# A change to a kernel

A Trainium2 kernel in raw Bass. Each change is traced through the code before it is run; then its result is given, and at the end why.

## The inputs

From the reference program:

~~~python
kernel_name = 'mk_decoder_preln_d1_seqx_r4_2f26c4'
~~~

The reference program's inputs, by name, type and shape:

~~~text
x: float32 [1, 2048, 256]
ctx_1024: float32 [1, 1601, 256]
L0_attn_W_qkv: float32 [256, 768]
L0_attn_b_qkv: float32 [768]
L0_attn_ln_w: float32 [256]
L0_attn_ln_b: float32 [256]
L0_xattn_Wq: float32 [256, 256]
L0_xattn_bq: float32 [256]
L0_xattn_Wk: float32 [256, 256]
L0_xattn_bk: float32 [256]
L0_xattn_Wv: float32 [256, 256]
L0_xattn_bv: float32 [256]
L0_xattn_Wo: float32 [256, 256]
L0_xattn_bo: float32 [256]
L0_ffn_Wq: float32 [256, 256]
L0_ffn_bq: float32 [256]
L0_ffn_Wk: float32 [256, 256]
L0_ffn_bk: float32 [256]
L0_ffn_Wv: float32 [256, 256]
L0_ffn_bv: float32 [256]
L0_ffn_Wo: float32 [256, 256]
L0_ffn_bo: float32 [256]
L0_ffn_router_w: float32 [256, 1]
L0_ffn_router_b: float32 [1]
L0_ffn_W1: float32 [4, 256, 1024]
L0_ffn_b1: float32 [4, 1024]
L0_ffn_W2: float32 [4, 1024, 256]
L0_ffn_b2: float32 [4, 256]
L0_ffn_ln1_g: float32 [256]
L0_ffn_ln1_b: float32 [256]
L0_ffn_ln2_g: float32 [256]
L0_ffn_ln2_b: float32 [256]
~~~

## The kernel

This version passes the check below. Parts that the changes do not touch are left out, as marked.

~~~python
import concourse.bass as bass
from concourse import mybir
from contextlib import ExitStack
def decoder_layer_kernel(nc, io, out):
    fp32, fp16, i32 = mybir.dt.float32, mybir.dt.float16, mybir.dt.int32
    ALU = mybir.AluOpType
    ACT = mybir.ActivationFunctionType
    AX = mybir.AxisListType
    P = 128
    T, C = io["x"].shape[1:]
    S_CTX = io["ctx_1024"].shape[1]
    NT = T // P
    KC = C // P
    GRP = 4
    NG = NT // GRP
    QG = GRP * P
# ... lines 17 to 19 left out
    H, D = 16, C // 16
    SLOT = 64
    MROW = 3 * D
    NCT = -(-S_CTX // P)
    CTX_LAST = S_CTX - (NCT - 1) * P
    ctx = ExitStack()
    with ctx:
# ... lines 27 to 30 left out
        x_sb = sb("x_sb", [P, NT, C])
        src_sb = sb("src_sb", [P, NT, C])
        k_op = sb("k_op", [P, H // 2, T], fp16)
        v_aug = sb("v_aug", [P, NT, H, 2 * D])
        q_arena = sb("q_arena", [P, NT * H * SLOT // 2])
        attn_tok = sb("attn_tok", [P, NT, C])
        p_arena = sb("p_arena", [P, 4 * 1024])
        w_xq = sb("w_xq", [P, KC, C])
        w_xkv = sb("w_xkv", [P, KC, 2 * C])
        w_xo = sb("w_xo", [P, KC, C])
        w_fqkv = sb("w_fqkv", [P, KC, 3 * C])
        w_fo = sb("w_fo", [P, KC, C])
        ROWS = ["xattn_bq", "xattn_bk", "xattn_bv", "xattn_bo", "ffn_bq", "ffn_bk", "ffn_bv", "ffn_bo",
                "ffn_router_w", "ffn_ln1_g", "ffn_ln1_b", "ffn_ln2_g", "ffn_ln2_b"]
        rows = sb("rows", [P, len(ROWS), C])
        def row(name, n=1):
            i = ROWS.index(name)
            return rows[:, i:i + n, :].rearrange("p n c -> p (n c)")
        ident = sb("ident", [P, P])
        ident16 = sb("ident16", [P, P], fp16)
        band_mask = sb("band_mask", [P, 2 * P])
        stat6 = sb("stat6", [P, 4, 6])
# ... lines 53 to 55 left out
        E, F = io["L0_ffn_W1"].shape[0], io["L0_ffn_W1"].shape[2]
# ... lines 57 to 60 left out
        def carve(arena, at, *shape):
            n = 1
            for k in shape:
                n *= k
            v = arena[:, at:at + n]
            if len(shape) == 2:
                v = v.rearrange("p (a b) -> p a b", b=shape[1])
            if len(shape) == 3:
                v = v.rearrange("p (a b c) -> p a b c", b=shape[1], c=shape[2])
            return v
        q_op = q_arena[:, :].bitcast(fp16).rearrange("p (a t) -> p a t", a=H // 2)
        q_tok = sb("q_tok", [P, 2, H, SLOT], fp16)
# ... lines 73 to 80 left out
        xin = carve(p_arena, 0, 2, C)
        xT = carve(p_arena, 512, 2, KC, P)
        s_pair = [ctx.enter_context(nc.psum_tensor(f"s_pair{i}", [P, 1024], fp32)) for i in range(2)]
        singles = [ctx.enter_context(nc.psum_tensor(f"bank{i}", [P, 512], fp32)) for i in range(4, 8)]
        def bank(i):
            return s_pair[i // 2][:, (i % 2) * 512:(i % 2 + 1) * 512] if i < 4 else singles[i - 4][:, :]
# ... lines 87 to 92 left out
        def ticks(eng, n, depth, tick, head=GRP, unroll=GRP):
            loops = (n - head) // unroll
            for t in range(head):
                tick(t, t % unroll)
            with eng.Fori(head // unroll, head // unroll + loops) as g:
                for r in range(unroll):
                    tick(g * unroll + r, r)
            for t in range(head + loops * unroll, n + depth):
                tick(t, t % unroll)
        def tile_at(t, stage, n):
            if isinstance(t, int) and not 0 <= t - stage < n:
                return None
            return t - stage
        def some(t, least=1):
            return not isinstance(t, int) or t >= least
        block = ctx.enter_context(nc.Block())
        def norm_aggr(dve, ring, steps):
            dve.bn_aggr(mean_var[:, ring, :], stat6[:, ring, :]).then_inc(steps, 1)
        def norm_root(act, ring, steps, count, roots):
            act.wait_ge(steps, count + 2)
            act.activation(rstd[:, ring:ring + 1], mean_var[:, ring, 1:2], ACT.Sqrt, bias=eps_col[:, :]).then_inc(roots, 1)
        def norm_apply(dve, i, ring, source, dest, steps, count, roots):
            dve.wait_ge(roots, i + 1)
            dve.reciprocal(rstd[:, ring:ring + 1], rstd[:, ring:ring + 1]).then_inc(steps, 1)
            dve.wait_ge(steps, count + 3)
            dve.tensor_scalar(dest, source, mean_var[:, ring, 0:1], rstd[:, ring:ring + 1],
                              ALU.subtract, ALU.mult).then_inc(steps, 1)
        def band_tensor(pe):
# ... lines 121 to 123 left out
            def tick(t, r):
# ... lines 125 to 164 left out
        def band_scalar(act):
            act.wait_ge(s["const"], 1)
            def tick(t, r):
                if (i := tile_at(t, 3, NT)) is not None:
                    norm_root(act, 2 + (r - 3) % 2, s["band_out"], 5 * i, s["band_root"])
                if (i := tile_at(t, 0, NT)) is not None:
                    norm_root(act, r % 2, s["band_ln"], 4 * i, s["band_ln_root"])
                    act.wait_ge(s["band_xT_ps"], i + 1)
                    if some(i - 1):
                        act.wait_ge(s["band_qkv_ps"], i - 1)
                    act.activation(xT[:, r % 2, :, :], bank(r % 2)[:, 0:C].rearrange("p (k t) -> p k t", k=KC),
                                   ACT.Copy).then_inc(s["band_xT"], 1)
            ticks(act, NT, 3, tick)
        def band_vector(dve):
# ... lines 179 to 181 left out
            def tick(t, r):
# ... lines 183 to 227 left out
        def band_gpsimd(pool):
            pool.wait_ge(s["ld_band"], 16 * 5)
            def tick(t, r):
                if (i := tile_at(t, 1, NT)) is not None:
                    pool.wait_ge(s["band_ln"], 4 * i + 4)
                    pool.tensor_tensor(x_sb[:, i, :], x_sb[:, i, :], band_rows[:, 2, :], ALU.add).then_inc(s["band_xb"], 1)
            ticks(pool, NT, 1, tick)
        def weights_tensor(pe):
# ... lines 236 to 238 left out
            for w in range(4):
                for k in range(KC):
                    for o in range(KC):
                        last = pe.transpose(bank(w)[:, k * C + o * P:k * C + (o + 1) * P],
                                            w_xraw[:, w, o, k * P:(k + 1) * P], ident[:, :])
                last.then_inc(s["xw_ps"], 1)
        def weights_scalar(act):
            for w, dest in enumerate((w_xq[:, :, :], w_xkv[:, :, 0:C], w_xkv[:, :, C:2 * C], w_xo[:, :, :])):
# ... lines 247 to 461 stand in the diff
        nm_T = sb("nm_T", [P, 2, GRP, 32], fp16)
        o_sb = sb("o_sb", [P, QG])
        rden = sb("rden", [P, GRP * 4])
# ... lines 465 to 472 stand in the diff
                self.starts = [min(i * self.width, keys - self.width) for i in range(4)]
                self.s = {n: ctx.enter_context(nc.semaphore(f"{name}_{n}")) for n in (
                    "m_ready", "m_free", "nm", "nm_T", "q_max", "score", "exp", "pv", "o_sb", "recip")}
                self.item_slot, self.result_slot, at = {n: n for n in range(ITEMS + LEAD)}, {}, ITEMS + LEAD
# ... lines 477 to 489 left out
            def items_at(self, b, kt):
                parts = self.parts_at(b, kt)
# ... lines 492 to 497 left out
            def heads_at(self, b, kt):
                halves = [self.item(p // 2)[0] % 2 for p in self.parts_at(b, kt)][:4]
                if sorted(halves) != [0, 0, 1, 1]:
                    halves = [1, 1, 0, 0]
                free = {0: [0, 2], 1: [1, 3]}
                return tuple(free[1 - h].pop(0) for h in halves)
        def attention_tensor(pe, at):
            z = at.s
            def maximum(n, part):
                b, (a, c, qt), slot = n // ITEMS, at.item(n), at.item_slot[n]
                if part == 0 and slot >= 2:
                    pe.wait_ge(z["m_free"], slot - 1)
                rows, pair, at_q = slice(SLOT * (a % 2), SLOT * (a % 2) + MROW), b % 4 * 2 + a // 2, b // 4 * QG + qt * P
                k0 = at.starts[2 * c + part]
                last = pe.matmul(m_tile[slot % 2][:, part * 512:part * 512 + at.width], q_op[rows, pair, at_q:at_q + P],
                                 k_op[rows, pair, k0:k0 + at.width], start=True, stop=True, tile_position=(SLOT * (a % 2), 0))
                if part == 1:
                    last.then_inc(z["m_ready"], 1)
            def score(b, kt, i):
# ... lines 517 to 521 left out
                rows, pair = slice(SLOT * (a % 2), SLOT * (a % 2) + MROW + 1), b % 4 * 2 + a // 2
                pe.matmul(score_bank[k % 3][0:m, :], k_op[rows, pair, kt * P:kt * P + m], q_op[rows, pair, b // 4 * QG:(b // 4 + 1) * QG],
                          start=True, stop=True, tile_position=(SLOT * (a % 2), 0)).then_inc(z["score"], 1)
            def sums(unit, half):
                b, kt = unit // at.n, unit % at.n
                m, low, width = at.tiles[kt][1], half * QG // at.halves, QG // at.halves
# ... lines 528 to 530 left out
                for i, a in enumerate(at.heads_at(b, kt)):
                    last = pe.matmul(o_bank[32 * a:32 * a + 32, low:low + width], v_aug[0:m, kt, b % 4 * 4 + a, :],
                                     at.prob(4 * unit + i)[0:m, low:low + width], start=kt == 0 and half == 0, stop=kt == at.n - 1 and half == at.halves - 1,
                                     tile_position=(0, 32 * a))
                last.then_inc(z["pv"], 1)
            def turn_sums(b):
                slot = at.result_slot[b]
                pe.wait_ge(z["m_free"], slot - 1)
                pe.wait_ge(z["o_sb"], b + 1)
# ... lines 540 to 547 stand in the diff
                    for i in range(4):
                        score(b, kt, i)
                        if i < len(parts):
                            maximum(parts[i] // 2, parts[i] % 2)
                        if i == 1 and at.halves == 2 and unit >= 1:
# ... lines 553 to 582 left out
        def attention_vector(dve, at):
            z = at.s
            def maximum(n):
                b, (a, c, qt), slot = n // ITEMS, at.item(n), at.item_slot[n]
                dve.wait_ge(z["m_ready"], slot + 1)
                dve.tensor_reduce(nm_part[:, b % 2, qt, a, c:c + 1],
                                  m_tile[slot % 2][:, :].rearrange("p (h k) -> p h k", h=2)[:, :, 0:at.width],
                                  AX.XY, ALU.max, negate=True).then_inc(z["m_free"], 1)
                if n % ITEMS == ITEMS - 1:
                    dve.wait_ge(z["m_free"], slot + 1)
                    dve.tensor_reduce(nm[:, b % 2, :, 0:4], nm_part[:, b % 2, :, :, :], AX.X, ALU.min).then_inc(z["nm"], 1)
                    dve.wait_ge(z["nm"], b + 1)
                    if b >= 2:
                        dve.wait_ge(z["q_max"], 16 * 16 * (b - 1))
                    dve.transpose(nm_T[:, b % 2, :, :].rearrange("p q r -> p (q r)"),
                                  nm[:, b % 2, :, :].rearrange("p q r -> p (q r)")).then_inc(z["nm_T"], 1)
# ... lines 599 to 619 left out
        def attention_sync(sp, at):
            z = at.s
            for b in range(BLOCKS):
                sp.wait_ge(z["nm_T"], b + 1)
                for a in range(4):
                    for qt in range(GRP):
# ... lines 626 to 636 stand in the diff
            def tick(t, r):
                if (i := tile_at(t, 0, NT)) is not None:
                    if some(i - 1):
                        pool.wait_ge(post["post_aT_ps"], i - 1)
                    pool.tensor_copy(at_in[:, r % 2, :], attn_tok[:, i, :]).then_inc(post["post_at"], 1)
                if (i := tile_at(t, 3, NT)) is not None:
                    pool.wait_ge(post["post_norm"], i + 1)
                    if some(i - 1):
                        pool.wait_ge(post["post_key"], i - 1)
                    pool.tensor_tensor(product[:, (r - 3) % 2, :], src_sb[:, i, :], row("ffn_router_w"), ALU.mult).then_inc(post["post_product"], 1)
            ticks(pool, NT, 3, tick, HEAD, 2)
        def post_tensor(pe):
            z = post
            def tick(t, r):
# ... lines 651 to 665 left out
        def post_scalar(act):
            z = post
            def tick(t, r):
# ... lines 669 to 683 left out
        def post_vector(dve):
            z = post
            def tick(t, r):
# ... lines 687 to 731 left out
        cut = [1024 + NT]
# ... lines 733 to 741 left out
        place = small(E, NT)
        counts, full, first = small(E), small(E, NT), small(E)
        tiles_of, place_f = small(E), small(NT)
        after, slot_f = small(NS, E), small(NS)
        slot_expert = small(NS).bitcast(i32)
        dest, place_in, place_tile = (small(NT).bitcast(i32) for _ in range(3))
# ... lines 748 to 761 left out
        def moe_sync(sp):
# ... lines 763 to 766 left out
            sp.dma_start(w2_sb.rearrange("p (e c n) -> p e c n", e=E, c=FC),
                         io["L0_ffn_W2"].rearrange("e (c p) n -> p e c n", p=P)).then_inc(z["moe_weights"], 16)
            sp.dma_start(b2_rows, io["L0_ffn_b2"].rearrange("e n -> (e n)").partition_broadcast(P)).then_inc(z["moe_weights"], 16)
            for g in range(NG):
                sp.wait_ge(post["post_norm"], GRP * (g + 1))
                sp.dma_start(by_tile(x_rows)[:, GRP * g:GRP * (g + 1), :], src_sb[:, GRP * g:GRP * (g + 1), :]).then_inc(z["moe_rows_stored"], 16)
            sp.wait_ge(z["moe_stored0"], 16 * (NS - NS // 2))
            sp.wait_ge(z["moe_stored1"], 16 * (NS // 2))
        def moe_constants(pool):
# ... lines 776 to 778 left out
            pool.memset(before_token, 1.0).then_inc(z["moe_consts"], 1)
            pool.memset(ones, 1.0).then_inc(z["moe_consts"], 1)
# ... lines 781 to 787 stand in the diff
            z = moe
            pool.wait_ge(z["moe_rows_stored"], 16 * (1 + NG))
# ... lines 790 to 809 left out
        def moe_tensor(pe):
# ... lines 811 to 824 left out
            def tick(t, r):
# ... lines 826 to 854 left out
        def moe_scalar(act):
# ... lines 856 to 859 left out
            def tick(t, r):
                if (i := tile_at(t, 1, NS)) is not None:
                    e = act.value_load(slot_expert[0:1, bass.ds(i, 1)], min_val=0, max_val=E - 1)
                if (i := tile_at(t, 2, NS)) is not None:
                    q = (r - 2) % 2
                    act.wait_ge(z["moe_b1"], i + 1)
                    for c in range(FC):
                        if c % 4 == 0:
                            act.wait_ge(z["moe_h_ps"], FC * i + c + 4)
                        act.activation(hidden[:, q, c, :], bank(2 * q + c // 4)[:, (c % 4) * P:(c % 4 + 1) * P], ACT.Relu,
                                       bias=b1_use[:, c:c + 1]).then_inc(z["moe_relu"], 1)
# ... lines 871 to 882 left out
        def moe_vector(dve):
# ... lines 884 to 960 left out
            def tick(t, r):
# ... lines 962 to 997 left out
        def _(sp):
# ... lines 999 to 1004 left out
            sp.dma_start(band_rows[:, 2, :], io["L0_attn_ln_b"].partition_broadcast(P)).then_inc(s["ld_band"], 16)
            sp.dma_start(x_sb[:, GRP:NT, :], x_view[:, GRP:NT, :]).then_inc(s["ld_x"], 16)
            for w, n in enumerate(("Wq", "Wk", "Wv", "Wo")):
                sp.dma_start(w_xraw[:, w, :, :], io["L0_xattn_" + n].rearrange("(o p) i -> p o i", p=P)).then_inc(s["ld_xw"], 16)
            for n in ROWS:
                v = io["L0_" + n]
                v = v.rearrange("c o -> (c o)") if len(v.shape) == 2 else v
                sp.dma_start(row(n), v.partition_broadcast(P)).then_inc(s["ld_rows"], 16)
            sp.dma_start(b1_col[:, :, :], io["L0_ffn_b1"].rearrange("e (c p) -> p e c", p=P),
                         allow_slow_non_contiguous=True).then_inc(s["ld_small"], 16)
            sp.dma_start(router_bias[:, :], io["L0_ffn_router_b"].partition_broadcast(P)).then_inc(s["ld_small"], 16)
            for w, n in enumerate(("Wq", "Wk", "Wv")):
# ... lines 1017 to 1023 stand in the diff
            moe_sync(sp)
        @block.gpsimd
        def _(pool):
            pool.memset(eps_col[:, :], EPS).then_inc(s["const"], 1)
            pool.memset(ident[:, :], 0.0).then_inc(s["const_zero"], 1)
            pool.memset(ident16[:, :], 0.0).then_inc(s["const_zero"], 1)
# ... lines 1030 to 1039 left out
            pool.memset(v_aug[:, :, :, D:2 * D], 0.0).then_inc(s["v_const"], 1)
            pool.wait_ge(s["v_const"], 1)
            pool.memset(v_aug[:, :, :, D:D + 1], 1.0).then_inc(s["v_const"], 1)
            for q in range(2):
                pool.memset(k_tok[:, q, :, MROW:SLOT], 0.0).then_inc(s["k_const"], 1)
            pool.wait_ge(s["k_const"], 2)
            for q in range(2):
                pool.memset(k_tok[:, q, :, MROW:MROW + 1], 1.0).then_inc(s["k_const"], 1)
# ... lines 1048 to 1060 stand in the diff
        @block.tensor
        def _(pe):
            band_tensor(pe)
            weights_tensor(pe)
            pe.wait_ge(s["band_st"], NT)
            pe.wait_ge(s["band_out"], 5 * NT)
# ... lines 1067 to 1083 stand in the diff
            moe_tensor(pe)
        @block.scalar
# ... lines 1086 to 1095 stand in the diff
        @block.vector
        def _(dve):
# ... lines 1098 to 1107 stand in the diff
_NAMES = ["x", "ctx_1024"] + ["L0_attn_" + n for n in ("W_qkv", "b_qkv", "ln_w", "ln_b")] + \
    ["L0_xattn_" + n for n in ("Wq", "bq", "Wk", "bk", "Wv", "bv", "Wo", "bo")] + \
    ["L0_ffn_" + n for n in ("Wq", "bq", "Wk", "bk", "Wv", "bv", "Wo", "bo", "router_w", "router_b",
                             "W1", "b1", "W2", "b2", "ln1_g", "ln1_b", "ln2_g", "ln2_b")]
def kernel(**inputs):
# ... lines 1113 to 1117 left out
    arrays, io = {}, {}
    for name in _NAMES:
        a = _np.ascontiguousarray(inputs[name])
        arrays[f"in_{name}"] = a
        io[name] = nc.dram_tensor(f"in_{name}", a.shape, _mybir.dt.from_np(a.dtype), kind="ExternalInput").ap()
# ... lines 1123 to 1127 left out
~~~

## The check

Each version is built for the chip and then run in the instruction-level simulator with its race detector on. The run must end, and the outputs must be finite and agree with the reference within bounds. A version can fail by a data race, a semaphore race, a deadlock, NaN or inf, wrong values, a read of memory that it has not written, or a refusal by the build. The simulator fills memory that was never written with NaN and refuses most reads of bytes that still belong to an earlier tile.

## Change 1, to the kernel above

~~~diff
--- before.py
+++ after.py
@@ -247,215 +247,291 @@
                 act.wait_ge(s["xw_ps"], w + 1)
                 act.activation(dest, bank(w).rearrange("p (k n) -> p k n", k=KC), ACT.Copy).then_inc(s["xw"], 1)
         HEAD = 6
+        ITEMS = 32
+        LEAD = 12
         qk32 = carve(p_arena, 1024, 2, 2 * C)
         k_tok = carve(p_arena, 2048, 2, H * SLOT // 2)
         k_tok = k_tok.rearrange("p a b -> p (a b)").bitcast(fp16).rearrange("p (a h s) -> p a h s", h=H, s=SLOT)
-        at_in = carve(p_arena, 3072, 2, C)
+        beside_in = carve(p_arena, 3072, 2, C)
         aT = carve(p_arena, 3584, 2, KC, P)
+        def half(i, r):
+            return i // 2 if isinstance(i, int) else (i - r % 2) // 2
+        def turned_rows(arena):
+            return arena[:, :, :].rearrange("p i (k t) -> p i k t", k=KC)
+        def by_head(v):
+            return v.rearrange("p (h d) -> p h d", h=H)
         class Stage:
-            def __init__(self, name, tiles, weights, width, bias, has_q, has_kv, front=None, loaded=None, beside=False):
-                self.name, self.tiles, self.weights, self.width = name, tiles, weights, width
-                self.bias, self.has_q, self.has_kv, self.front, self.loaded = bias, has_q, has_kv, front, loaded
+            def __init__(self, name, tiles, kept_T, k=None, q=None, front=None, loaded=None, beside=False):
+                self.name, self.tiles, self.k, self.q, self.front, self.loaded = name, tiles, k, q, front, loaded
                 self.f = 1 if front else 0
-                self.s = {n: ctx.enter_context(nc.semaphore(f"{name}_{n}")) for n in (
-                    "in0", "in1", "ln", "root", "xT_ps", "xT", "proj", "sum", "v", "hi", "split", "copy", "kT", "kop", "qT", "qop",
-                    "at", "aT_ps", "aT", "o_ps", "kept", "res", "res_bias")}
-                self.xin, self.xT = (at_in, aT) if beside else (xin, xT)
-                self.qk = qk32[:, :, C:2 * C] if beside else qk32
-                self.xT_bank, self.proj_banks = (0, (1, 5)) if beside else (2, (3, 4))
-            def rows(self, t):
-                return CTX_LAST if self.loaded and isinstance(t, int) and t == NCT - 1 else P
+                self.kept_T = turned_rows(kept_T)
+                names = ["xT_ps", "xT"] + (["in0", "in1"] if loaded else ["ln", "root"])
+                names += ["aT_ps", "aT", "o_ps", "kept", "res", "res_bias"] if front else []
+                names += ["k_proj", "k_sum", "k_hi", "k_lo", "k_dup", "kT", "kop"] if k else []
+                names += ["q_proj", "q_sum", "q_hi", "q_lo", "q_dup", "qT", "qop"] if q else []
+                self.s = {n: ctx.enter_context(nc.semaphore(f"{name}_{n}")) for n in names}
+                self.xin, self.xT_bank, self.q_bank = (beside_in, 0, 1) if beside else (xin, 2, 5)
+            def rows(self, i):
+                return CTX_LAST if self.loaded and i == NCT - 1 else P
+            def tile(self, t, stage):
+                return t - stage if 0 <= t - stage < self.tiles else None
+            def q_tile(self, t, stage):
+                return t - stage if self.q and 0 <= t - stage < GRP else None
         def stage_tensor(pe, st):
-            z, f, n = st.s, st.f, st.tiles
-            def tick(t, r):
-                if (i := tile_at(t, f + 2, n)) is not None:
-                    q, m = (r - f - 2) % 2, st.rows(i)
+            z, f = st.s, st.f
+            def tick(t):
+                if st.k and (i := st.tile(t, f + 2)) is not None:
                     pe.wait_ge(z["xT"], i + 1)
-                    if some(i - 1):
-                        pe.wait_ge(z["split"], i - 1)
-                    for at in range(0, st.width, 512):
-                        w = min(512, st.width - at)
-                        dest = bank(st.proj_banks[q] if at == 0 else 5)[0:m, 0:w]
-                        if at and some(i):
-                            pe.wait_ge(z["v"], i)
-                        for k in range(KC):
-                            last = pe.matmul(dest, st.xT[:, q, k, 0:m], st.weights[:, k, at:at + w],
-                                             start=k == 0, stop=k == KC - 1)
-                    last.then_inc(z["proj"], 1)
-                if (i := tile_at(t, f + 1, n)) is not None:
-                    q, m = (r - f - 1) % 2, st.rows(i)
+                    if i >= 2:
+                        pe.wait_ge(z["k_sum"], i - 1)
+                    m = st.rows(i)
+                    for k in range(KC):
+                        last = pe.matmul(bank(3 + i % 2)[0:m, 0:C], st.kept_T[:, i, k, 0:m], st.k[0][:, k, :], start=k == 0, stop=k == KC - 1)
+                    last.then_inc(z["k_proj"], 1)
+                if (i := st.q_tile(t, f + 2)) is not None:
+                    pe.wait_ge(z["xT"], i + 1)
+                    if i:
+                        pe.wait_ge(z["q_sum"], i)
+                    for k in range(KC):
+                        last = pe.matmul(bank(st.q_bank)[:, 0:C], st.kept_T[:, i, k, :], st.q[0][:, k, :], start=k == 0, stop=k == KC - 1)
+                    last.then_inc(z["q_proj"], 1)
+                if (i := st.tile(t, f + 1)) is not None:
+                    m = st.rows(i)
                     if st.loaded:
-                        pe.wait_ge(z[f"in{q}"], 16 * half(i, r - f - 1) + 16)
+                        pe.wait_ge(z[f"in{i % 2}"], 16 * (i // 2) + 16)
                     else:
                         pe.wait_ge(z["ln"], 4 * i + 4)
-                    if some(i):
+                    if i:
                         pe.wait_ge(z["xT"], i)
                     for k in range(KC):
-                        last = pe.transpose(bank(st.xT_bank)[:, k * P:k * P + m], st.xin[0:m, q, k * P:(k + 1) * P], ident[0:m, 0:m])
+                        last = pe.transpose(bank(st.xT_bank)[:, k * P:k * P + m], st.xin[0:m, i % 2, k * P:(k + 1) * P], ident[0:m, 0:m])
                     last.then_inc(z["xT_ps"], 1)
-                if st.front and (i := tile_at(t, 1, n)) is not None:
+                if st.front and (i := st.tile(t, 1)) is not None:
                     pe.wait_ge(z["aT"], i + 1)
-                    if some(i):
+                    if i:
                         pe.wait_ge(z["res"], i)
                     for k in range(KC):
-                        last = pe.matmul(bank(1)[:, 0:C], aT[:, (r - 1) % 2, k, :], st.front[:, k, :],
-                                         start=k == 0, stop=k == KC - 1)
+                        last = pe.matmul(bank(1)[:, 0:C], aT[:, i % 2, k, :], st.front[:, k, :], start=k == 0, stop=k == KC - 1)
                     last.then_inc(z["o_ps"], 1)
-                if st.front and (i := tile_at(t, 0, n)) is not None:
-                    pe.wait_ge(z["at"], i + 1)
-                    if some(i):
+                if st.front and (i := st.tile(t, 0)) is not None:
+                    if i:
                         pe.wait_ge(z["aT"], i)
                     for k in range(KC):
-                        last = pe.transpose(bank(0)[:, k * P:(k + 1) * P], at_in[:, r % 2, k * P:(k + 1) * P], ident[:, :])
+                        last = pe.transpose(bank(0)[:, k * P:(k + 1) * P], attn_tok[:, i, k * P:(k + 1) * P], ident[:, :])
                     last.then_inc(z["aT_ps"], 1)
-                if st.has_kv and (i := tile_at(t, f + 3, n)) is not None:
-                    q, m = (r - f - 3) % 2, st.rows(i)
-                    pe.wait_ge(z["split"], i + 1)
-                    pe.wait_ge(z["copy"], i + 1)
-                    if some(i):
+                if st.k and (i := st.tile(t, f + 3)) is not None:
+                    m = st.rows(i)
+                    pe.wait_ge(z["k_lo"], i + 1)
+                    pe.wait_ge(z["k_dup"], i + 1)
+                    if i:
                         pe.wait_ge(z["kop"], i)
                     for pair in range(H // 2):
                         last = pe.transpose(bank(6).bitcast(fp16)[:, pair * P:pair * P + m],
-                                            k_tok[0:m, q, 2 * pair:2 * pair + 2, :].rearrange("p h s -> p (h s)"),
+                                            k_tok[0:m, i % 2, 2 * pair:2 * pair + 2, :].rearrange("p h s -> p (h s)"),
                                             ident16[0:m, 0:m])
                     last.then_inc(z["kT"], 1)
-                if st.has_q and (i := tile_at(t, f + 3, n)) is not None:
-                    q = (r - f - 3) % 2
-                    pe.wait_ge(z["split"], i + 1)
-                    pe.wait_ge(z["copy"], i + 1)
-                    if some(i):
+                if (i := st.q_tile(t, f + 3)) is not None:
+                    pe.wait_ge(z["q_lo"], i + 1)
+                    pe.wait_ge(z["q_dup"], i + 1)
+                    if i:
                         pe.wait_ge(z["qop"], i)
                     for pair in range(H // 2):
                         last = pe.transpose(bank(7).bitcast(fp16)[:, pair * P:(pair + 1) * P],
-                                            q_tok[:, q, 2 * pair:2 * pair + 2, :].rearrange("p h s -> p (h s)"), ident16[:, :])
+                                            q_tok[:, i % 2, 2 * pair:2 * pair + 2, :].rearrange("p h s -> p (h s)"), ident16[:, :])
                     last.then_inc(z["qT"], 1)
             return tick
         def stage_scalar(act, st):
-            z, f, n = st.s, st.f, st.tiles
-            def tick(t, r):
-                if (i := tile_at(t, f + 1, n)) is not None:
-                    q, m = (r - f - 1) % 2, st.rows(i)
+            z, f = st.s, st.f
+            def tick(t):
+                if (i := st.tile(t, f + 1)) is not None:
+                    m = st.rows(i)
                     act.wait_ge(z["xT_ps"], i + 1)
-                    if some(i - 1):
-                        act.wait_ge(z["proj"], i - 1)
-                    act.activation(st.xT[:, q, :, 0:m], bank(st.xT_bank)[:, 0:C].rearrange("p (k t) -> p k t", k=KC)[:, :, 0:m],
+                    act.activation(st.kept_T[:, i, :, 0:m], bank(st.xT_bank)[:, 0:C].rearrange("p (k t) -> p k t", k=KC)[:, :, 0:m],
                                    ACT.Copy).then_inc(z["xT"], 1)
-                if st.front and (i := tile_at(t, 0, n)) is not None:
+                if st.front and (i := st.tile(t, 0)) is not None:
                     act.wait_ge(z["aT_ps"], i + 1)
-                    if some(i - 1):
+                    if i >= 2:
                         act.wait_ge(z["o_ps"], i - 1)
-                    act.activation(aT[:, r % 2, :, :], bank(0)[:, 0:C].rearrange("p (k t) -> p k t", k=KC),
+                    act.activation(aT[:, i % 2, :, :], bank(0)[:, 0:C].rearrange("p (k t) -> p k t", k=KC),
                                    ACT.Copy).then_inc(z["aT"], 1)
-                if (i := tile_at(t, f + 2, n)) is not None:
-                    q, m = (r - f - 2) % 2, st.rows(i)
-                    act.wait_ge(z["hi"], i + 1)
-                    if st.has_q:
-                        last = act.activation(q_tok[0:m, q, :, D:2 * D], q_tok[0:m, q, :, 0:D], ACT.Copy)
-                    if st.has_kv:
-                        last = act.activation(k_tok[0:m, q, :, 2 * D:3 * D], k_tok[0:m, q, :, 0:D], ACT.Copy)
-                    last.then_inc(z["copy"], 1)
-                if not st.loaded and (i := tile_at(t, f, n)) is not None:
-                    norm_root(act, (r - f) % 2, z["ln"], 4 * i, z["root"])
-                if st.has_kv and (i := tile_at(t, f + 3, n)) is not None:
+                if st.k and (i := st.tile(t, f + 2)) is not None:
+                    m = st.rows(i)
+                    act.wait_ge(z["k_hi"], i + 1)
+                    act.activation(k_tok[0:m, i % 2, :, 2 * D:3 * D], k_tok[0:m, i % 2, :, 0:D], ACT.Copy).then_inc(z["k_dup"], 1)
+                if (i := st.q_tile(t, f + 2)) is not None:
+                    act.wait_ge(z["q_hi"], i + 1)
+                    act.activation(q_tok[:, i % 2, :, D:2 * D], q_tok[:, i % 2, :, 0:D], ACT.Copy).then_inc(z["q_dup"], 1)
+                if not st.loaded and (i := st.tile(t, f)) is not None:
+                    norm_root(act, i % 2, z["ln"], 4 * i, z["root"])
+                if st.k and (i := st.tile(t, f + 3)) is not None:
                     m = st.rows(i)
                     act.wait_ge(z["kT"], i + 1)
-                    act.activation(k_op[:, :, bass.ds(i * P, m)],
-                                   bank(6).bitcast(fp16).rearrange("p (h t) -> p h t", t=P)[:, :, 0:m],
+                    act.activation(k_op[:, :, i * P:i * P + m], bank(6).bitcast(fp16).rearrange("p (h t) -> p h t", t=P)[:, :, 0:m],
                                    ACT.Copy).then_inc(z["kop"], 1)
-                if st.has_q and (i := tile_at(t, f + 3, n)) is not None:
+                if (i := st.q_tile(t, f + 3)) is not None:
                     act.wait_ge(z["qT"], i + 1)
-                    act.activation(q_op[:, :, bass.ds(i * P, P)],
-                                   bank(7).bitcast(fp16).rearrange("p (h t) -> p h t", t=P),
+                    act.activation(q_op[:, :, i * P:(i + 1) * P], bank(7).bitcast(fp16).rearrange("p (h t) -> p h t", t=P),
                                    ACT.Copy).then_inc(z["qop"], 1)
             return tick
         def stage_vector(dve, st):
-            z, f, n = st.s, st.f, st.tiles
-            ck = C if st.has_q else 0
-            first = C * (st.has_q + st.has_kv)
-            def tick(t, r):
-                i, b = tile_at(t, f + 2, n), None if st.loaded else tile_at(t, f, n)
+            z, f = st.s, st.f
+            def tick(t):
+                i, qi, b = st.tile(t, f + 2) if st.k else None, st.q_tile(t, f + 2), None if st.loaded else st.tile(t, f)
                 if i is not None:
-                    q, m = (r - f - 2) % 2, st.rows(i)
-                    dve.wait_ge(z["proj"], i + 1)
-                    dve.tensor_tensor(st.qk[0:m, q, 0:first], bank(st.proj_banks[q])[0:m, 0:first], row(st.bias, first // C)[0:m, :],
-                                      ALU.add).then_inc(z["sum"], 1)
+                    m, k32 = st.rows(i), qk32[:, i % 2, C:2 * C]
+                    dve.wait_ge(z["k_proj"], i + 1)
+                    dve.tensor_tensor(k32[0:m, :], bank(3 + i % 2)[0:m, 0:C], row(st.k[1])[0:m, :], ALU.add).then_inc(z["k_sum"], 1)
+                if qi is not None:
+                    q32 = qk32[:, qi % 2, 0:C]
+                    dve.wait_ge(z["q_proj"], qi + 1)
+                    dve.tensor_tensor(q32, bank(st.q_bank)[:, 0:C], row(st.q[1]), ALU.add).then_inc(z["q_sum"], 1)
                 if st.front and b is not None:
                     dve.wait_ge(z["o_ps"], b + 1)
                     dve.wait_ge(z["res_bias"], b + 1)
                     dve.tensor_tensor(x_sb[:, b, :], bank(1)[:, 0:C], x_sb[:, b, :], ALU.add).then_inc(z["res"], 1)
                     dve.wait_ge(z["res"], b + 1)
-                if i is not None and st.has_kv:
-                    v_ps = bank(5)[0:m, 0:C] if first == 2 * C else bank(st.proj_banks[q])[0:m, C:2 * C]
-                    dve.tensor_tensor(v_aug[0:m, i, :, 0:D], v_ps.rearrange("p (h d) -> p h d", h=H),
-                                      row(st.bias, 3)[0:m, first:first + C].rearrange("p (h d) -> p h d", h=H)
-                                      if st.has_q else row(st.bias, 2)[0:m, C:2 * C].rearrange("p (h d) -> p h d", h=H),
-                                      ALU.add).then_inc(z["v"], 1)
+                if i is not None:
+                    dve.wait_ge(z["k_sum"], i + 1)
+                    if i >= 2:
+                        dve.wait_ge(z["kT"], i - 1)
+                    dve.tensor_copy(k_tok[0:m, i % 2, :, 0:D], by_head(k32[0:m, :])).then_inc(z["k_hi"], 1)
+                if qi is not None:
+                    dve.wait_ge(z["q_sum"], qi + 1)
+                    if qi >= 2:
+                        dve.wait_ge(z["qT"], qi - 1)
+                    dve.tensor_copy(q_tok[:, qi % 2, :, 0:D], by_head(q32)).then_inc(z["q_hi"], 1)
                 if b is not None:
-                    dve.bn_stats(stat6[:, (r - f) % 2, :], x_sb[:, b, :]).then_inc(z["ln"], 1)
+                    dve.bn_stats(stat6[:, b % 2, :], x_sb[:, b, :]).then_inc(z["ln"], 1)
+                if i is not None:
+                    dve.wait_ge(z["k_hi"], i + 1)
+                    dve.tensor_tensor(k_tok[0:m, i % 2, :, D:2 * D], by_head(k32[0:m, :]), k_tok[0:m, i % 2, :, 0:D], ALU.subtract).then_inc(z["k_lo"], 1)
+                if qi is not None:
+                    dve.wait_ge(z["q_hi"], qi + 1)
+                    dve.tensor_tensor(q_tok[:, qi % 2, :, 2 * D:3 * D], by_head(q32), q_tok[:, qi % 2, :, 0:D], ALU.subtract).then_inc(z["q_lo"], 1)
+                if b is not None:
                     dve.wait_ge(z["ln"], 4 * b + 1)
-                if i is not None:
-                    dve.wait_ge(z["sum"], i + 1)
-                    parts = []
-                    if st.has_q:
-                        if some(i - 1):
-                            dve.wait_ge(z["qT"], i - 1)
-                        parts.append((q_tok[0:m, q, :, :], 2 * D, st.qk[0:m, q, 0:C].rearrange("p (h d) -> p h d", h=H)))
-                    if st.has_kv:
-                        if some(i - 1):
-                            dve.wait_ge(z["kT"], i - 1)
-                        parts.append((k_tok[0:m, q, :, :], D, st.qk[0:m, q, ck:ck + C].rearrange("p (h d) -> p h d", h=H)))
-                    for op, _, full in parts:
-                        last = dve.tensor_copy(op[:, :, 0:D], full)
-                    last.then_inc(z["hi"], 1)
-                    dve.wait_ge(z["hi"], i + 1)
-                    for op, lo, full in parts:
-                        last = dve.tensor_tensor(op[:, :, lo:lo + D], full, op[:, :, 0:D], ALU.subtract)
-                    last.then_inc(z["split"], 1)
-                if not st.loaded and (i := tile_at(t, f, n)) is not None:
-                    norm_aggr(dve, (r - f) % 2, z["ln"])
-                    if some(i - 1):
-                        dve.wait_ge(z["xT_ps"], i - 1)
+                    norm_aggr(dve, b % 2, z["ln"])
+                    if b >= 2:
+                        dve.wait_ge(z["xT_ps"], b - 1)
                         if st.front:
-                            dve.wait_ge(z["kept"], i - 1)
-                    norm_apply(dve, i, (r - f) % 2, x_sb[:, i, :], st.xin[:, (r - f) % 2, :], z["ln"], 4 * i, z["root"])
+                            dve.wait_ge(z["kept"], b - 1)
+                    norm_apply(dve, b, b % 2, x_sb[:, b, :], st.xin[:, b % 2, :], z["ln"], 4 * b, z["root"])
             return tick
         def stage_gpsimd(pool, st):
-            z, f, n = st.s, st.f, st.tiles
-            def tick(t, r):
-                if st.front and (i := tile_at(t, 0, n)) is not None:
-                    if some(i - 1):
-                        pool.wait_ge(z["aT_ps"], i - 1)
+            z = st.s
+            def tick(t):
+                if (i := st.tile(t, 0)) is not None:
                     pool.tensor_tensor(x_sb[:, i, :], x_sb[:, i, :], row("xattn_bo"), ALU.add).then_inc(z["res_bias"], 1)
-                    pool.tensor_copy(at_in[:, r % 2, :], attn_tok[:, i, :]).then_inc(z["at"], 1)
-                if st.front and (i := tile_at(t, f + 1, n)) is not None:
+                if (i := st.tile(t, 2)) is not None:
                     pool.wait_ge(z["ln"], 4 * i + 4)
-                    pool.tensor_tensor(src_sb[:, i, :], st.xin[:, (r - f - 1) % 2, :], row("ffn_bo"), ALU.add).then_inc(z["kept"], 1)
-            ticks(pool, n, f + 3, tick, HEAD, 2)
-        def half(i, r):
-            return i // 2 if isinstance(i, int) else (i - r % 2) // 2
+                    pool.tensor_tensor(src_sb[:, i, :], st.xin[:, i % 2, :], row("ffn_bo"), ALU.add).then_inc(z["kept"], 1)
+            return tick
         def stage_sync(sp, st):
-            z, n = st.s, st.tiles
-            def tick(t, r):
-                m = st.rows(t)
-                if some(t - 1):
-                    sp.wait_ge(z["xT_ps"], t - 1)
-                sp.dma_start(xin[0:m, r % 2, :], st.loaded[bass.ds(t * P, m), :]).then_inc(z[f"in{r % 2}"], 16)
-            ticks(sp, n, 0, tick, HEAD, 2)
-        ctx_kv = Stage("ctx", NCT, w_xkv, 2 * C, "xattn_bk", has_q=False, has_kv=True, loaded=io["ctx_1024"][0])
-        cross_q = Stage("xq", NT, w_xq, C, "xattn_bq", has_q=True, has_kv=False, beside=True)
-        self_qkv = Stage("self", NT, w_fqkv, 3 * C, "ffn_bq", has_q=True, has_kv=True, front=w_xo)
-        def run_stage(eng, tick_of, st):
-            ticks(eng, st.tiles, st.f + 3, tick_of(eng, st), HEAD, 2)
-        def run_beside(eng, tick_of, a, b):
-            tick_a, tick_b = tick_of(eng, a), tick_of(eng, b)
-            def tick(t, r):
-                tick_a(t, r)
-                tick_b(t, r)
-            ticks(eng, a.tiles, b.tiles - a.tiles + 3, tick, HEAD, 2)
+            z = st.s
+            for i in range(st.tiles):
+                m = st.rows(i)
+                if i >= 2:
+                    sp.wait_ge(z["xT_ps"], i - 1)
+                sp.dma_start(xin[0:m, i % 2, :], st.loaded[i * P:i * P + m, :]).then_inc(z[f"in{i % 2}"], 16)
+        def run_stages(eng, tick_of, *stages):
+            run = [(st, tick_of(eng, st)) for st in stages]
+            for t in range(max(st.tiles + st.f + 3 for st in stages)):
+                for st, tick in run:
+                    tick(t)
+        ctx_k = Stage("ctx", NCT, attn_tok, k=(w_xkv[:, :, 0:C], "xattn_bk"), loaded=io["ctx_1024"][0])
+        cross_q = Stage("xq", NT, src_sb, q=(w_xq[:, :, :], "xattn_bq"), beside=True)
+        self_qk = Stage("self", NT, attn_tok, k=(w_fqkv[:, :, C:2 * C], "ffn_bk"), q=(w_fqkv[:, :, 0:C], "ffn_bq"), front=w_xo)
+        class Late:
+            QUERIES = NT - GRP
+            def __init__(self, name, keys, keys_T, v, queries, q):
+                self.keys, self.keys_T, self.v, self.queries, self.q = keys, turned_rows(keys_T), v, queries, q
+                self.queries_T = queries.kept_T
+                self.s = {n: ctx.enter_context(nc.semaphore(f"{name}_late_{n}")) for n in (
+                    "v_ps", "v", "v_bias", "q_ps", "q32", "q_sum", "q_hi", "q_lo", "q_dup", "qT", "qop")}
+                self.tiles = -(-keys // P)
+            def rows(self, i):
+                return min(P, self.keys - i * P)
+            def query_at(self, n):
+                return n // 3 if n % 3 == 0 and n // 3 < self.QUERIES else None
+            def value_at(self, n):
+                i = n // 3 if n % 3 == 1 and n // 3 < self.QUERIES + 2 else n // 3 + 2 if n % 3 == 0 and n // 3 >= self.QUERIES else None
+                return i if i is not None and i < self.tiles else None
+            def turn_at(self, n):
+                return n // 3 - 1 if n % 3 == 2 and 0 < n // 3 <= self.QUERIES else None
+            def dup_at(self, n):
+                return n // 3 if n % 3 == 2 and n // 3 < self.QUERIES else None
+        v_bank, q32_bank, turn_bank = bank(4), bank(5), bank(6)
+        q32_ring = carve(p_arena, 1024, 2, C)
+        def late_tensor(pe, lt, n):
+            z = lt.s
+            if (j := lt.query_at(n)) is not None:
+                if j:
+                    pe.wait_ge(z["q32"], j)
+                for k in range(KC):
+                    last = pe.matmul(q32_bank[:, 0:C], lt.queries_T[:, GRP + j, k, :], lt.q[0][:, k, :], start=k == 0, stop=k == KC - 1)
+                last.then_inc(z["q_ps"], 1)
+            if (i := lt.value_at(n)) is not None:
+                m = lt.rows(i)
+                if i:
+                    pe.wait_ge(z["v"], i)
+                for k in range(KC):
+                    last = pe.matmul(v_bank[0:m, 0:C], lt.keys_T[:, i, k, 0:m], lt.v[0][:, k, :], start=k == 0, stop=k == KC - 1)
+                last.then_inc(z["v_ps"], 1)
+            if (j := lt.turn_at(n)) is not None:
+                pe.wait_ge(z["q_lo"], j + 1)
+                pe.wait_ge(z["q_dup"], j + 1)
+                if j:
+                    pe.wait_ge(z["qop"], j)
+                for pair in range(H // 2):
+                    last = pe.transpose(turn_bank.bitcast(fp16)[:, pair * P:(pair + 1) * P],
+                                        q_tok[:, j % 2, 2 * pair:2 * pair + 2, :].rearrange("p h s -> p (h s)"), ident16[:, :])
+                last.then_inc(z["qT"], 1)
+        def late_tensor_done(pe, lt):
+            pe.wait_ge(lt.s["v"], lt.tiles)
+            pe.wait_ge(lt.s["q32"], lt.QUERIES)
+            pe.wait_ge(lt.s["qop"], lt.QUERIES)
+            pe.wait_ge(lt.s["v_bias"], lt.tiles)
+        def late_scalar(act, lt):
+            z = lt.s
+            for n in range(ITEMS + LEAD):
+                if (j := lt.query_at(n)) is not None:
+                    act.wait_ge(z["q_ps"], j + 1)
+                    if j >= 2:
+                        act.wait_ge(z["q_lo"], j - 1)
+                    act.activation(q32_ring[:, j % 2, :], q32_bank[:, 0:C], ACT.Copy).then_inc(z["q32"], 1)
+                if (i := lt.value_at(n)) is not None:
+                    m = lt.rows(i)
+                    act.wait_ge(z["v_ps"], i + 1)
+                    act.activation(v_aug[0:m, i, :, 0:D], by_head(v_bank[0:m, 0:C]), ACT.Copy).then_inc(z["v"], 1)
+                if (j := lt.dup_at(n)) is not None:
+                    act.wait_ge(z["q_hi"], j + 1)
+                    act.activation(q_tok[:, j % 2, :, D:2 * D], q_tok[:, j % 2, :, 0:D], ACT.Copy).then_inc(z["q_dup"], 1)
+                if (j := lt.turn_at(n)) is not None:
+                    act.wait_ge(z["qT"], j + 1)
+                    act.activation(q_op[:, :, (GRP + j) * P:(GRP + j + 1) * P], turn_bank.bitcast(fp16).rearrange("p (h t) -> p h t", t=P),
+                                   ACT.Copy).then_inc(z["qop"], 1)
+        def late_gpsimd(pool, lt):
+            z = lt.s
+            pool.wait_ge(lt.queries.s["qT"], GRP)
+            for n in range(ITEMS + LEAD):
+                if (j := lt.query_at(n)) is not None:
+                    q32 = q32_ring[:, j % 2, :]
+                    pool.wait_ge(z["q32"], j + 1)
+                    pool.tensor_tensor(q32, q32, row(lt.q[1]), ALU.add).then_inc(z["q_sum"], 1)
+                    pool.wait_ge(z["q_sum"], j + 1)
+                    if j >= 2:
+                        pool.wait_ge(z["qT"], j - 1)
+                    pool.tensor_copy(q_tok[:, j % 2, :, 0:D], by_head(q32)).then_inc(z["q_hi"], 1)
+                    pool.wait_ge(z["q_hi"], j + 1)
+                    pool.tensor_tensor(q_tok[:, j % 2, :, 2 * D:3 * D], by_head(q32), q_tok[:, j % 2, :, 0:D], ALU.subtract).then_inc(z["q_lo"], 1)
+                if (i := lt.value_at(n)) is not None:
+                    m = lt.rows(i)
+                    pool.wait_ge(z["v"], i + 1)
+                    pool.tensor_tensor(v_aug[0:m, i, :, 0:D], v_aug[0:m, i, :, 0:D], by_head(row(lt.v[1])[0:m, :]), ALU.add).then_inc(z["v_bias"], 1)
+        cross_late = Late("x", S_CTX, attn_tok, (w_xkv[:, :, C:2 * C], "xattn_bv"), cross_q, (w_xq[:, :, :], "xattn_bq"))
+        self_late = Late("s", T, attn_tok, (w_fqkv[:, :, 2 * C:3 * C], "ffn_bv"), self_qk, (w_fqkv[:, :, 0:C], "ffn_bq"))
         SCALE = float(D) ** -0.5
         BLOCKS = 4 * NG
-        ITEMS = 32
-        LEAD = 12
         RESULT_AT = 3
         nm_part = sb("nm_part", [P, 2, GRP, 4, 2])
         nm = sb("nm", [P, 2, GRP, 32], fp16)
@@ -465,8 +541,9 @@
         prob_ring = carve(p_arena, 0, 8, QG)
         m_tile, score_bank, o_bank = s_pair, [bank(i) for i in range(4, 7)], bank(7)
         class Attention:
-            def __init__(self, name, keys, halves):
+            def __init__(self, name, keys, late, halves):
                 self.halves = halves
+                self.late = late
                 self.tiles = [(i, min(P, keys - i * P)) for i in range(-(-keys // P))]
                 self.n = len(self.tiles)
                 self.width = -(-keys // 4)
@@ -540,8 +617,11 @@
                 for q in range(GRP):
                     last = pe.transpose(m_tile[slot % 2][:, q * P:(q + 1) * P], o_sb[:, q * P:(q + 1) * P], ident[:, :])
                 last.then_inc(z["m_ready"], 1)
-            for part in range(2 * (ITEMS + LEAD)):
-                maximum(part // 2, part % 2)
+            for n in range(ITEMS + LEAD):
+                maximum(n, 0)
+                maximum(n, 1)
+                late_tensor(pe, at.late, n)
+            late_tensor_done(pe, at.late)
             for b in range(BLOCKS):
                 for kt in range(at.n):
                     parts, unit = at.parts_at(b, kt), at.n * b + kt
@@ -626,11 +706,12 @@
                         row, at_q = SLOT * (a % 2) + MROW, b // 4 * QG + qt * P
                         sp.dma_start(q_op[row:row + 1, b % 4 * 2 + a // 2, at_q:at_q + P].rearrange("p (i r) -> p i r", i=4),
                                      nm_T[a:P:32, b % 2, qt, :]).then_inc(z["q_max"], 16)
-        cross = Attention("cross", S_CTX, 2)
-        selfa = Attention("selfa", T, 2)
+        cross = Attention("cross", S_CTX, cross_late, 2)
+        selfa = Attention("selfa", T, self_late, 2)
         post = sems(*("post_" + n for n in ("at", "aT_ps", "aT", "o_ps", "ln", "root", "norm", "apply", "product", "key")))
         post_sum = band_tmp
         product = xin
+        at_in = beside_in
         key = carve(p_arena, 1024, NT)
         def post_gpsimd(pool):
             pool.wait_ge(selfa.s["m_free"], selfa.slots)
@@ -781,7 +862,7 @@
             pool.wait_ge(z["moe_consts"], 4)
             pool.affine_select(out=before_token, in_=before_token, compare_op=ALU.is_ge, fill=0.0, base=-1,
                                pattern=[[1, P]], channel_multiplier=-1).then_inc(z["moe_consts"], 1)
-            pool.wait_ge(self_qkv.s["ln"], 4 * NT)
+            pool.wait_ge(self_qk.s["ln"], 4 * NT)
             pool.tensor_tensor(x_sb[:, :, :], x_sb[:, :, :], row("ffn_ln2_b").unsqueeze(1).broadcast_to([P, NT, C]),
                                ALU.add).then_inc(moe["moe_xb"], 1)
         def moe_gpsimd(pool):
@@ -1017,7 +1098,7 @@
                 sp.dma_start(w_fqkv[:, :, w * C:(w + 1) * C], io["L0_ffn_" + n].rearrange("(k p) n -> p k n", p=P)).then_inc(s["ld_fw"], 16)
             sp.dma_start(w_fo[:, :, :], io["L0_ffn_Wo"].rearrange("(k p) n -> p k n", p=P)).then_inc(s["ld_fw"], 16)
             sp.wait_ge(s["band_xT_ps"], NT)
-            stage_sync(sp, ctx_kv)
+            stage_sync(sp, ctx_k)
             attention_sync(sp, cross)
             moe_store(sp)
             attention_sync(sp, selfa)
@@ -1048,13 +1129,15 @@
             pool.memset(q_tok[:, :, :, MROW:SLOT], 0.0).then_inc(s["q_const"], 1)
             pool.memset(nm[:, :, :, :], 0.0).then_inc(s["q_const"], 1)
             band_gpsimd(pool)
+            late_gpsimd(pool, cross_late)
             pool.wait_ge(cross.s["m_free"], cross.slots)
             for q in range(2):
                 pool.memset(k_tok[:, q, :, MROW:SLOT], 0.0).then_inc(s["k_const"], 1)
             pool.wait_ge(s["k_const"], 6)
             for q in range(2):
                 pool.memset(k_tok[:, q, :, MROW:MROW + 1], 1.0).then_inc(s["k_const"], 1)
-            stage_gpsimd(pool, self_qkv)
+            run_stages(pool, stage_gpsimd, self_qk)
+            late_gpsimd(pool, self_late)
             moe_constants(pool)
             post_gpsimd(pool)
             moe_gpsimd(pool)
@@ -1067,17 +1150,18 @@
             pe.wait_ge(s["xw"], 4)
             pe.wait_ge(s["k_const"], 4)
             pe.wait_ge(s["q_const"], 1)
-            run_beside(pe, stage_tensor, ctx_kv, cross_q)
-            pe.wait_ge(cross_q.s["qop"], NT)
+            run_stages(pe, stage_tensor, ctx_k, cross_q)
+            pe.wait_ge(cross_q.s["qop"], GRP)
+            pe.wait_ge(cross_q.s["xT"], NT)
             pe.wait_ge(s["v_const"], 2)
-            pe.wait_ge(ctx_kv.s["kop"], NCT)
+            pe.wait_ge(ctx_k.s["kop"], NCT)
             attention_tensor(pe, cross)
             pe.wait_ge(cross.s["m_free"], cross.slots)
             pe.wait_ge(s["k_const"], 8)
             pe.wait_ge(s["ld_fw"], 16 * 4)
-            run_stage(pe, stage_tensor, self_qkv)
-            pe.wait_ge(self_qkv.s["kop"], NT)
-            pe.wait_ge(self_qkv.s["qop"], NT)
+            run_stages(pe, stage_tensor, self_qk)
+            pe.wait_ge(self_qk.s["kop"], NT)
+            pe.wait_ge(self_qk.s["qop"], GRP)
             attention_tensor(pe, selfa)
             pe.wait_ge(selfa.s["m_free"], selfa.slots)
             post_tensor(pe)
@@ -1086,10 +1170,12 @@
         def _(act):
             band_scalar(act)
             weights_scalar(act)
-            run_beside(act, stage_scalar, ctx_kv, cross_q)
+            run_stages(act, stage_scalar, ctx_k, cross_q)
+            late_scalar(act, cross_late)
             attention_scalar(act, cross)
-            run_stage(act, stage_scalar, self_qkv)
-            act.wait_ge(self_qkv.s["kept"], NT)
+            run_stages(act, stage_scalar, self_qk)
+            act.wait_ge(self_qk.s["kept"], NT)
+            late_scalar(act, self_late)
             attention_scalar(act, selfa)
             post_scalar(act)
             moe_scalar(act)
@@ -1098,10 +1184,10 @@
             band_vector(dve)
             dve.wait_ge(s["ld_rows"], 16 * len(ROWS))
             dve.wait_ge(s["xw_ps"], 4)
-            run_beside(dve, stage_vector, ctx_kv, cross_q)
+            run_stages(dve, stage_vector, ctx_k, cross_q)
             dve.wait_ge(s["q_const"], 2)
             attention_vector(dve, cross)
-            run_stage(dve, stage_vector, self_qkv)
+            run_stages(dve, stage_vector, self_qk)
             attention_vector(dve, selfa)
             post_vector(dve)
             moe_vector(dve)
~~~

### Trace

1. The diff, hunk by hunk.
- Stage hunk: `ITEMS`, `LEAD` move up. `Stage` keeps transposed rows in `kept_T` (`attn_tok` for ctx and self, `src_sb` for cross_q). Per-part semaphores (`k_sum`, `k_hi`, `k_lo`, `q_*`). Query work is limited to GRP tiles and v leaves the stage. The loops are unrolled.
- Same hunk, class `Late`: v projection and remaining queries, banks 4, 5, 6, `q32_ring` in `p_arena`, semaphores `v_ps`, `v`, `v_bias`, `q_ps` to `qop`, schedules `query_at`, `value_at`, `turn_at`, `dup_at`.
- `Attention` takes `late`. The `attention_tensor` prelude calls `late_tensor` per item, then `late_tensor_done`.
- `at_in = beside_in`; renames `self_qkv` to `self_qk`, `ctx_kv` to `ctx_k`.
- Engine bodies: `run_stages`, `late_gpsimd`, `late_scalar`; PE waits `qop` for GRP tiles and `xT` for NT.

2. Does a new write of `src_sb` or `attn_tok` in the first stages meet an older reader? ACT writes `st.kept_T[:, i, :, 0:m]` after `act.wait_ge(z["xT_ps"], i + 1)`. PE reaches those transposes only after `weights_tensor`, `pe.wait_ge(s["band_st"], NT)` and `pe.wait_ge(s["band_out"], 5 * NT)`, so the band's counted work precedes the write.

3. In the self stage `attn_tok` is both source and destination. PE transposes tile i from `attn_tok` at tick i (`aT_ps`). ACT writes `kept_T[:, i]` only after `xT_ps` reaches i+1, issued on PE at tick i+2. The Trainium skill (TensorE) states that matmuls start and complete in program order, so the read of tile i is over. This one closes at `act.wait_ge(z["xT_ps"], i + 1)`.

4. `k_tok` and `q_tok` rings in the stage: `tensor_copy` into slot i%2 waits `kT` >= i-1 for i >= 2; for i=2 that is 1, the release of tile 0. ACT's dup waits `k_hi`, the subtract waits `k_hi`, PE waits `k_lo` and `k_dup`. `k32` slot i%2 is rewritten at i+2 by the same DVE queue after the tick that waited `k_hi` and issued `k_lo`; PE's `k_proj` for i+2 can run earlier but writes only PSUM. The next `k_sum` write into the slot follows other DVE waits: `k_hi` i+2, waited in tile i+1's tick, is raised by a `tensor_copy` that DVE issues after tile i's `k_lo`, so the read of tile i is over; `kT` i+1 is waited only afterwards. Nothing shows a failure there.

5. PSUM banks. Stage: ctx uses 2, 3, 4, 6; cross_q uses 0, 1 and 7; self uses 0, 1, 2, 3, 4, 5, 6, 7. Late uses 4, 5, 6 while the prelude maxima use `m_tile = s_pair`, banks 0 to 3. Scores take banks 4 to 6 only after `late_tensor_done`, which waits `v`, `q32`, `qop`. Distinct banks, and the reuse is gated.

6. `q32_ring` occupies words 1024 to 1536 of `p_arena`, inside `qk32` and also inside `prob_ring` (0 to 4096). First ACT write waits `q_ps` 1, which PE issues after `kop` and `qop` waits that follow `k_lo` and `q_lo`. The exp writes come after scores, after `qop` reached QUERIES. Closed by `pe.wait_ge(lt.s["qop"], lt.QUERIES)`.

7. `q_op` during the prelude: late writes tiles from GRP up. Block 0 and the 12 lead items of block 1 are group 0 (`b // 4 * QG`), tiles 0 to 3, and the SP `q_max` DMAs for those blocks hit the same group. Disjoint columns.

8. Now the `Late` schedules against their counters. Let Q = QUERIES = NT - 4. NT itself is not printed as a number, so Q is kept symbolic, with Q = 12 (NT = 16) as the worked case. The loop is `n` in 0 to 43.
- `query_at`: n = 0, 3, ..., 33 gives j = 0 to 11.
- `dup_at`: n = 2, ..., 35 gives j = 0 to 11.
- `turn_at`: n = 5, ..., 38 gives j = 0 to 11. All are ascending.

9. `value_at`: `n // 3 if n % 3 == 1 and n // 3 < self.QUERIES + 2 else n // 3 + 2 if n % 3 == 0 and n // 3 >= self.QUERIES`.
- n = 1, 4, ..., 34 give i = 0, ..., 11.
- n = 36: remainder 0 and 12 >= 12, so i = 14.
- n = 37: remainder 1 and 12 < 14, so i = 12.
- n = 39: i = 15. n = 40: i = 13.
Is i = 14 filtered out? Only `i < self.tiles` filters. For `self_late`, keys = T, so tiles = NT = 16 and 14 stays. The order is 11, 14, 12, 15, 13, not ascending.

10. Do the waits tolerate that order? They count by tile index, not by visit. PE at n = 36: `if i: pe.wait_ge(z["v"], i)` asks for `v` >= 14. ACT increments `v` once per value; tiles 0 to 11 have been visited, so `v` can be at most 12. ACT at n = 36 itself waits `act.wait_ge(z["v_ps"], i + 1)`, that is 15, while `v_ps` is 12. The next `v_ps` increment is on the matmul behind PE's wait. Pool at n = 36 waits `v` >= 15. PE, ACT and Pool all stop for good, since no other line increments `s_late_v` or `s_late_v_ps`.

11. Does another NT rescue it? For any Q with 3Q <= 43, n = 3Q yields i = Q + 2 with only Q values visited; since tiles = Q + 4 the item exists, and PE waits `v` >= Q + 2 against at most Q. For larger Q the 44 items do not reach all queries, and `late_tensor_done` waits `q32` or `qop` >= QUERIES in vain. So the self attention hangs for every NT.

12. The cross attention: `tiles` is from S_CTX. If it is at most Q + 2 (13 tiles for 1601 keys with Q = 12), the second branch is always filtered and order stays 0 to 12; cross then completes. If it were larger, the hang would come sooner, in cross.

13. The remaining places. `late_gpsimd` issues `q_tok` writes after `pool.wait_ge(lt.queries.s["qT"], GRP)`, and reuse of slots waits `qT` >= j-1. GpSimd operands are SBUF only (`q32`, `q_tok`, `v_aug`, rows), legal. `v_bias` for all tiles is awaited by PE before sums.

14. Weighing: the buffers and banks that were traced are ordered by printed waits. The certain fault is the out-of-order `value_at` with index-counted waits, independent of schedule. The forecast is that the run stops in the prelude of the self attention, PE waiting on `v`, ACT on `v_ps` and Pool on `v`: a deadlock.

Verdict before the run: it deadlocks (chance of passing: 4 in 100).

### Result

The version deadlocked.

~~~text
DeadlockException: Deadlock detected!
simulate(): machine quiescent with 65 timeline(s) still parked — deadlock:
  core 0 I-1036: parked on SemWait { wait: SyncWait { sync_type: semaphore, id: 186, ant_name: Some("s_late_v"), wait_mode: sem_ge_imm, wait_value: Some(15), wait_reg: None }, receive_overhead_ns: 35 }
  core 0 I-17696: parked on SemWait { wait: SyncWait { sync_type: semaphore, id: 185, ant_name: Some("s_late_v_ps"), wait_mode: sem_ge_imm, wait_value: Some(15), wait_reg: None }, receive_overhead_ns: 8 }
[cut]
~~~

## Trying a fix

Steps 9 and 10 found it. `s_late_v` at 15 is Pool's `i + 1` for value 14, and `s_late_v_ps` at 15 is ACT's; PE's wait for 14 is not among the lines before the cut. `value_at` must yield 12 to 15 in order.

~~~diff
--- before.py
+++ after.py
@@ -455,5 +455,5 @@
                 return n // 3 if n % 3 == 0 and n // 3 < self.QUERIES else None
             def value_at(self, n):
-                i = n // 3 if n % 3 == 1 and n // 3 < self.QUERIES + 2 else n // 3 + 2 if n % 3 == 0 and n // 3 >= self.QUERIES else None
+                i = n // 3 if n % 3 == 1 and n // 3 < self.QUERIES else 2 * (n // 3) - self.QUERIES + n % 3 if n % 3 < 2 and n // 3 >= self.QUERIES else None
                 return i if i is not None and i < self.tiles else None
             def turn_at(self, n):
~~~

With `QUERIES` 12, items 36, 37, 39 and 40 now give values 12, 13, 14 and 15; items 42 and 43 give 16 and 17, which the tile filter drops. Each index equals the number of values visited, so all counted waits can be met. Cross keeps its 13 values, as S_CTX is 1601. The remaining risk is a race or a wrong value in the self attention or later, which the hang hid. Chance of passing: 83 in 100.

The patched version passed the check.

The run confirms the ascending order: the check passes, and no race or wrong value showed in the later parts that the hang had hidden. The patch cures the fault, since the waits are unchanged and each can now be met. It adds no wait and gives up no part of the change. The printed schedules show no second place with the slip. The patched version was not run on a chip.

## Why change 1 failed

The rule comes from the code: `v` and `v_ps` rise by one per visited tile, so a tile's index can stand for a count only if the tiles are visited in ascending order from 0 without gaps. Before the change, v was made in the stage loop, which takes tiles one by one through `tile_at`.

A chip would likely hang too: the Trainium skill's page on debugging hangs lists unsatisfiable semaphore waits as a cause.

The trace in hindsight. Steps 9 and 10 decided it.

Step 11 is wrong for larger Q. With Q = 15, `query_at` reaches j = 14 at n = 42, so all 15 are projected; `turn_at`, ending at j = 12 (n = 41), falls short. Cross, with the 13 tiles of step 12, then stops first: its `late_tensor_done` asks `qop` for 15 and gets 13. The self attention is not reached, so "the self attention hangs for every NT" in step 11 and "cross then completes" in step 12 fail from Q = 14 on.

Step 2 rests on left-out band lines for what `band_out` and `band_st` cover.

The result settles the size that step 8 kept open: `QUERIES` is 12 and NT is 16. It also bears out step 12 at that size, since the parked waits are the self attention's, so cross got past its prelude.

To carry over. When a schedule function chooses which tile each step handles and the waits use the tile's index as a completion count, list its output through the tail of the loop and check that it ascends from 0 without gaps.
